# Heterogeneous graph attention layer followed by a gated relational graph convolution

A Trainium2 kernel in raw Bass, and a series of changes to it. Each change is traced through the code, then its result is given.

The kernel first builds key/value and query tables in DRAM, in seven steps of four 121-node tiles, the last step holding two. For the `kvT` and `q` jobs PE multiplies, ACT keeps the high part and DVE the low part; `tab` jobs alternate between ACT and DVE, and SP stores the staged tiles. After `tables_over` come 26 rounds in which Pool gathers table rows by edge and the other engines compute attention, messages and gates, and then a second pass of 26 rounds writes the output. Each engine runs its own program, ordered against the others only by counting semaphores such as `t_filled`, `t_act`, `t_dve`, `t_stored` and `q_stored`. The buffers of `l_life` reuse the bytes of the closed stack `t_life`.

## The inputs

The reference program's inputs, by name, type and shape:

~~~text
x: float32 [3125, 256]
src: int32 [50000]
dst: int32 [50000]
edge_type_16: int32 [50000]
edge_type_5: int32 [50000]
edge_weight1: float32 [50000, 1]
node_type_3: int32 [3125]
L0_gnn_Wk: float32 [3, 256, 256]
L0_gnn_Wq: float32 [3, 256, 256]
L0_gnn_Wv: float32 [3, 256, 256]
L0_gnn_Ratt: float32 [5, 8, 32, 32]
L0_gnn_Rmsg: float32 [5, 8, 32, 32]
L0_gnn_pri: float32 [5, 8]
L0_gnn_Wa: float32 [3, 256, 256]
L0_gnn_skip: float32 [3]
L1_gnn_weight: float32 [16, 256, 256]
L1_gnn_gate_weight: float32 [16, 256, 1]
~~~

## The kernel

This version passes the check below. Parts that the changes do not touch are left out, as marked.

~~~python
from contextlib import ExitStack
import concourse.bass as bass
from concourse import mybir
F32 = mybir.dt.float32
F32R = mybir.dt.float32r
I32 = mybir.dt.int32
ALU = mybir.AluOpType
ACT = mybir.ActivationFunctionType
AX = mybir.AxisListType
P = 128
C = 256
HALVES = C // P
H, D = 8, 32
NT, ET, RT = 3, 5, 16
N, E = 3125, 50000
NODES = 121
ROUNDS = -(-N // NODES)
U = 16
G, GU = 4, 4
ROUND_EDGES = P * U
EPAD = E + ROUND_EDGES
COUNT_COLS = -(-E // P)
FAR = 1 << 20
BIG = 1e30
ROW = 2 * C + H
SUPER = 4
STEPS = -(-ROUNDS // SUPER)
TILES = STEPS * SUPER
NPAD = TILES * NODES
EPS = 1e-5
CHUNKS = RT // 2
QB = U // 2 // 2
MB = CHUNKS // 2
META = STEPS - 1
EARLY = 4
LAST = ROUNDS // 2 - 1
PARTS = 4
WINDOWS = -(-E // ROUND_EDGES)
EDGES = WINDOWS * ROUND_EDGES
FIELDS = 6
LB = 4
TABS = 6
QUADS = (ROUNDS - 2) // LB
def take(eng, sem, value):
    eng.wait_ge(sem, value)
    eng.sem_clear(sem)
class Round:
    def __init__(self, eng, i, par, again=False):
        self.eng, self.i, self.par = eng, i, par
        self.tile = 2 * i + (par - ROUNDS if again else par)
        self.number = 2 * i + par
        self.done = 2 * i + (par + 1)
        self.before = 2 * i + (par - 1)
        self.first = isinstance(i, int) and self.number == 0
        self.final = isinstance(i, int) and self.number == ROUNDS - 1
    @property
    def older(self):
        return None if isinstance(self.i, int) and self.i == 0 else Round(self.eng, self.i - 1, self.par)
    def nth(self, n, k):
        return self.i * (2 * n) + (self.par * n + k)
    def loads(self, n):
        return self.i * (16 * n) + 16 * n
    def stores_before(self):
        return self.i * 32 + 16 * self.par
    def stores(self):
        return self.i * 32 + 16 * (self.par + 1)
    def last(self):
        return Round(self.eng, self.i, 0) if self.par else Round(self.eng, self.i - 1, 1)
    def next(self):
        return Round(self.eng, self.i, 1) if self.par == 0 else Round(self.eng, self.i + 1, 0)
class Turn:
    def __init__(self, eng, i, q):
        self.eng, self.i, self.q, self.par = eng, i, q, q % 2
        self.number = i * LB + (q - 2)
        self.done = i * LB + (q - 1)
        self.again = i * LB + (q - 5)
        self.used = i * 128 + (128 if q >= 2 else 0)
    @property
    def refills(self):
        return not (isinstance(self.i, int) and self.number < LB)
    def loads(self, n):
        return self.i * (32 * n) + 16 * n * (self.q // 2)
    def stores_before(self):
        return self.i * (16 * LB) + 16 * (self.q - 2)
    def ahead(self):
        return Turn(self.eng, self.i, self.q + 2) if self.q < 2 else Turn(self.eng, self.i + 1, self.q - 2)
def turns(eng, body):
    for q in (2, 3):
        body(Turn(eng, 0, q))
# ... lines 90 to 96 left out
def settle(eng, sem):
    eng.wait_ge(sem, 1)
def wait(eng, sem, value):
    if not (isinstance(value, int) and value <= 0):
        eng.wait_ge(sem, value)
def build(nc, x, nt_rows, rec, dst_lines, norm, dst_grid, Wk, Wq, Wv, Ratt, Rmsg, pri, Wa, skip, Wr, gate_w, out):
    ktab = nc.dram_tensor("kv_table", [ROUNDS * NODES * ET, 2 * C], F32).ap()
    qtab = nc.dram_tensor("query_table", [ROUNDS * NODES, 2 * C], F32).ap()
    x1tab = nc.dram_tensor("x1_table", [ROUNDS * NODES, C], F32).ap()
    mtab = nc.dram_tensor("message_table", [ROUNDS * NODES * RT, C], F32).ap()
    ktab_n = ktab.rearrange("(n r) c -> n (r c)", r=ET)
    mtab_n = mtab.rearrange("(n r) c -> n (r c)", r=RT)
    scores_d, maxima_d, weights_d = (nc.dram_tensor(n, [H, EDGES], F32).ap()
                                     for n in ("scores_all", "maxima_all", "weights_all"))
    ctx = ExitStack()
    with ctx:
        def sb(name, shape, dt=F32, life=ctx):
            return life.enter_context(nc.sbuf_tensor(name, shape, dt))
        def sem(name):
            return ctx.enter_context(nc.semaphore(name))
        def sems(name, n):
            return [sem(f"{name}{k}") for k in range(n)]
# ... lines 119 to 152 left out
        SN = SUPER * NODES
        with ExitStack() as t_life:
            def tsb(name, shape, dt=F32):
                return sb(name, shape, dt, t_life)
            w_r = tsb("w_r", [P, 2, 3, NT, HALVES, C], F32R)
            grid_i = tsb("grid_i", [P, COUNT_COLS], I32)
            x_all = tsb("x_all", [NODES, TILES + SUPER, C])
            rel_r = tsb("rel_r", [P, 2, 2, HALVES, ET, P], F32R)
            xm = tsb("xm", [NODES, NT, SUPER, C])
            kvT_r = tsb("kvT_r", [P, 2, 2, HALVES, SN], F32R)
            with ExitStack() as first_life:
                w_in = sb("w_in", [P, 3, NT, HALVES, C], F32, first_life)
                rel = sb("rel", [P, 2, HALVES, ET, P], F32, first_life)
            tstage = tsb("tstage", [NODES, 2, ET, 2 * C])
            qstage_r = tsb("qstage_r", [NODES, SUPER, 2, C], F32R)
            recs = tsb("recs", [P, ROUNDS, U, FIELDS], I32)
            cell = tsb("cell", [P, 2, ROUNDS, U])
            grid_f = tsb("grid_f", [P, COUNT_COLS])
            grid_o = tsb("grid_o", [P, COUNT_COLS])
            cnt = tsb("cnt", [P, ROUNDS])
            pris = tsb("pris", [P, HALVES, ET])
            nt_i = tsb("nt_i", [P, TILES], I32)
            skips = tsb("skips", [P, NT])
            xmT_r = tsb("xmT_r", [P, 2, NT, HALVES, SN], F32R)
            same = tsb("same", [P, ROUNDS, 2, U])
            line = tsb("line", [P, 2, ROUNDS * U])
        with ExitStack() as l_life:
            def lsb(name, shape, dt=F32):
                return sb(name, shape, dt, l_life)
            xb = lsb("xb", [NODES, 2, C])
            x1 = lsb("x1", [NODES, 2, C])
            z = lsb("z", [NODES, C])
            kv = lsb("kv", [P, 2, U, ROW])
            with ExitStack() as m_life:
                def msb(name, shape, dt=F32):
                    return sb(name, shape, dt, m_life)
                wr_r = msb("wr_r", [P, 2, HALVES, RT, C], F32R)
                mstage = msb("mstage", [NODES, 2, RT // PARTS, C])
# ... lines 191 to 194 left out
                S = msb("S", [P, H, U])
                masks = msb("masks", [P, 2, H, U])
                m2 = masks
                FB = msb("FB", [P, 2, H, U])
# ... lines 199 to 214 left out
        g_local = S[:, 0, :]
        g_acc = carry_room[:NODES, 0:C + H]
        g_lines = kv[:, :, :, :].rearrange("p b u c -> p (b u c)")
        RW = ROUND_EDGES
        g_val, g_mask, g_run = (g_lines[:H, k * (RW + 1):(k + 1) * (RW + 1)] for k in range(3))
        g_here, g_beside, g_score = (g_lines[:H, 3 * (RW + 1) + k * RW:3 * (RW + 1) + (k + 1) * RW] for k in range(3))
        g_here, g_beside = g_here.bitcast(I32), g_beside.bitcast(I32)
        bank = [ctx.enter_context(nc.psum_tensor(f"bank{k}", [P, 512], F32)) for k in range(8)]
        b_x1T = bank[5][:, C:C + HALVES * NODES]
        b_ends = bank[2][:H, 0:2 * P]
        b_gate = bank[5][:NODES, 0:RT]
        b_l = (bank[0], bank[1], bank[2], bank[4])
        b_qe, b_ohT, b_agg, b_tmp, b_out, b_m = bank[0:2], bank[2], bank[3], bank[4], bank[5], bank[6:8]
        ld_grid, ld_x, ld_wa, ld_wr, ld_gw, ld_rel, ld_small, ld_rec = (sem(n) for n in (
            "ld_grid", "ld_x", "ld_wa", "ld_wr", "ld_gw", "ld_rel", "ld_small", "ld_rec"))
        ld_types = sem("ld_types")
        ld_x0, ld_w, w_high, w_low = sem("ld_x0"), sems("ld_w", 3), sem("w_high"), sem("w_low")
        rel_high, rel_low, wr_high, wr_low, gw_high, gw_low = (sem(n) for n in (
            "rel_high", "rel_low", "wr_high", "wr_low", "gw_high", "gw_low"))
        const_ready, zeroed, rel_ready, ident_high = (sem(n) for n in (
# ... lines 235 to 272 left out
        g_in, g_idx, g_rows, g_landed, g_scored, g_stored, g_out, g_less, g_exp, g_weighted, g_summed, g_next, g_link = (
            sem("g_" + n) for n in ("in", "idx", "rows", "landed", "scored", "stored", "out", "less", "exp",
                                    "weighted", "summed", "next", "link"))
        block = ctx.enter_context(nc.Block())
        PASSES = ((0, 0), (0, 1), (1, 0))
        class Plan:
            def __init__(self, tiles, last=False):
                self.width = tiles * NODES
                queries = [("q", t) for t in range(tiles)]
                tables = [[("tab", t, q) for q in range(TABS)] for t in range(tiles)]
                self.jobs = ([("kvT", k, h) for k in range(2) for h in range(HALVES)]
                             + (sum(tables, []) + queries if last else
                                tables[0] + queries[0:2] + tables[1] + queries[2:4] + tables[2] + tables[3]))
                act = [k for k in range(len(self.jobs)) if self.on_act(k)]
                dve = [k for k in range(len(self.jobs)) if self.on_dve(k)]
                self.nth_on_act = {k: n + 1 for n, k in enumerate(act)}
                self.nth_on_dve = {k: n + 1 for n, k in enumerate(dve)}
                self.turns = {} if last else {len(self.jobs) - 2 * NX + 2 * n: n for n in range(NX)}
            def on_act(self, k):
                kind = self.jobs[k]
                return kind[0] != "tab" or (kind[1] + kind[2]) % 2 == 0
            def on_dve(self, k):
                return self.jobs[k][0] != "tab" or not self.on_act(k)
            def last_of_tile(self, nth, t):
                return max(n for k, n in nth.items() if self.jobs[k][:2] == ("tab", t))
            def query(self, nth, t):
                return nth[self.jobs.index(("q", t))]
        TURNS = [(t, h) for t in range(NT) for h in range(HALVES)]
        NX = len(TURNS)
        LEFT = ROUNDS - (STEPS - 1) * SUPER
        full, final = Plan(SUPER), Plan(LEFT, last=True)
        NJ, NA, ND, JB = len(full.jobs), len(full.nth_on_act), len(full.nth_on_dve), 6
        def rounds(eng, body):
            for par in range(2):
                body(Round(eng, 0, par))
            with eng.Fori(1, LAST) as i:
                for par in range(2):
                    body(Round(eng, i, par))
            for par in range(2):
                body(Round(eng, LAST, par))
        def general(eng):
            eng.wait_ge(l_out, 16 * ROUNDS)
            eng.wait_ge(overfull_ready, 1)
            return eng.If(eng.value_load(overfull[0:1, 0:1], min_val=0, max_val=E) > 0)
        def tiles(eng, body):
            with eng.Fori(ROUNDS // 2, ROUNDS) as i:
                for par in range(2):
                    body(Round(eng, i, par, again=True))
        def table_part(eng, s, job, b):
            _, t, q = job
            st = tstage[:NODES, t % 2, :, :]
            eng.wait_ge(t_stored[t % 2], s * 32 + 16 * (t // 2))
            if q < 4:
                return st[:, 0:3, q * P:(q + 1) * P], b[:NODES, 0:3 * P].rearrange("p (r n) -> p r n", r=3)
# ... lines 327 to 330 left out
        def _(sp):
# ... lines 332 to 335 left out
            x_tiles = x.rearrange("(j p) c -> p j c", p=NODES)
            sp.dma_start(x_all[:, 0:SUPER, :], x_tiles[:, 0:SUPER, :]).then_inc(ld_x0, 16)
            for k, w in enumerate((Wk, Wv, Wq)):
                sp.dma_start(w_in[:, k, :, :, :], w.rearrange("t (h p) n -> p t h n", p=P)).then_inc(ld_w[k], 16)
            sp.dma_start(grid_i[:, :], dst_grid).then_inc(ld_grid, 16)
            sp.wait_ge(zeroed, 1)
            for k, r in enumerate((Ratt, Rmsg)):
                for h in range(H):
                    q = D * (h % 4)
                    sp.dma_start(rel[q:q + D, k, h // 4, :, q:q + D],
                                 r[:, h].rearrange("r d f -> d r f")).then_inc(ld_rel, 16)
            for h in range(H):
                q = D * (h % 4)
                sp.dma_start(pris[q:q + D, h // 4, :], pri[h:h + 1, :].to_broadcast([D, ET])).then_inc(ld_rel, 16)
            sp.dma_start(x_all[:, SUPER:TILES, :], x_tiles[:, SUPER:, :]).then_inc(ld_x, 16)
            def store_table(s, plan, t, to):
                sp.wait_ge(t_act, s * NA + plan.last_of_tile(plan.nth_on_act, t))
                sp.wait_ge(t_dve, s * ND + plan.last_of_tile(plan.nth_on_dve, t))
                sp.dma_start(to, tstage[:, t % 2, :, :].rearrange("p r c -> p (r c)")).then_inc(t_stored[t % 2], 16)
            def store_queries(s, plan, t, to):
                sp.wait_ge(t_act, s * NA + plan.query(plan.nth_on_act, t))
                sp.wait_ge(t_dve, s * ND + plan.query(plan.nth_on_dve, t))
                sp.dma_start(to, qstage_r[:, t, :, :].rearrange("p k c -> p (k c)").bitcast(F32)).then_inc(q_stored[t % 2], 16)
            def store_tables(s):
                def nodes(t):
                    return bass.ds(s * SN + (t - SUPER) * NODES, NODES)
                for t in range(SUPER):
                    store_table(s, full, t, ktab_n[nodes(t), :])
                    if t < 2:
                        for q in (2 * t, 2 * t + 1):
                            store_queries(s, full, q, qtab[nodes(q), :])
            with sp.Fori(1, STEPS) as s:
                store_tables(s)
            done = STEPS * SN - SN
            for t in range(LEFT):
                store_table(STEPS, final, t, ktab_n[done + t * NODES:done + (t + 1) * NODES, :])
            for t in range(LEFT):
                store_queries(STEPS, final, t, qtab[done + t * NODES:done + (t + 1) * NODES, :])
            for k in range(2):
                sp.wait_ge(q_stored[k], 16 * (ROUNDS // 2 + 2))
            sp.wait_ge(tables_over, 1)
            def load(r):
                wait(sp, qe_used[1], r.nth(QB, -QB))
                sp.dma_start(qb_r[:, r.par, :, :].rearrange("p k c -> p (k c)").bitcast(F32),
                             qtab[bass.ds(r.number * NODES, NODES), :]).then_inc(q_loaded[r.par], 16)
                wait(sp, xs_ready, r.before)
                sp.dma_start(xb[:NODES, r.par, :], x[bass.ds(r.number * NODES, NODES), :]).then_inc(x_loaded[r.par], 16)
            def store_x1(f):
                sp.wait_ge(x1_ready, f.done)
                sp.dma_start(x1tab[bass.ds(f.tile * NODES, NODES), :], x1[:NODES, f.par, :]).then_inc(x1_stored, 16)
            def store_messages(f):
                for b in range(PARTS):
# ... lines 388 to 405 left out
            def l1(r):
                wait(sp, l_z, r.before)
                sp.dma_start(xb[:NODES, r.par, :], x1tab[bass.ds(r.number * NODES, NODES), :]).then_inc(l_x[r.par], 16)
                if not r.first:
                    last(r.last())
            def last(f):
                sp.wait_ge(l_y, f.done)
                sp.dma_start(out[bass.ds(f.tile * NODES, NODES), :], x1[:NODES, f.par, :]).then_inc(l_out, 16)
            rounds(sp, l1)
            last(Round(sp, LAST, 1))
            with general(sp):
                def window(w):
                    return bass.ds(w * ROUND_EDGES, ROUND_EDGES)
                def load_records(w):
                    sp.dma_start(g_rec_w, rec[window(w), :].rearrange("(p u) f -> p u f", p=P)).then_inc(g_in, 16)
                def store_line(table, w, line):
                    sp.dma_start(table[:, window(w)], line).then_inc(g_stored, 16)
                    take(sp, g_stored, 16)
                def load_neighbours(w, side):
                    for k, to in ((0, g_here), (side, g_beside)):
                        sp.dma_start(to, dst_lines[k:k + 1, window(w)].to_broadcast([H, ROUND_EDGES])
                                     ).then_inc(g_in, 16)
# ... lines 428 to 444 left out
                for h in range(HALVES):
                    sp.dma_start(wr[:, h, :, :], Wr[:, h * P:(h + 1) * P, :].rearrange("r p n -> p r n")).then_inc(ld_wa, 16)
                def tile0(f):
                    sp.dma_start(xb[:NODES, f.par, :], x[bass.ds(f.tile * NODES, NODES), :]).then_inc(x_loaded[f.par], 16)
                    with sp.Fori(0, WINDOWS) as w:
                        load_records(w)
# ... lines 451 to 456 left out
                def tile1(f):
                    sp.dma_start(xb[:NODES, f.par, :], x1tab[bass.ds(f.tile * NODES, NODES), :]).then_inc(l_x[f.par], 16)
                    with sp.Fori(0, WINDOWS) as w:
                        load_records(w)
# ... lines 461 to 466 left out
        def _(pool):
            pool.memset(rel[:, :, :, :, :], 0.0).then_inc(zeroed, 1)
            pool.memset(ident[:, :], 0.0).then_inc(pool_step, 1)
            pool.memset(ones[:, :], 1.0)
# ... lines 471 to 479 left out
            pool.affine_select(out=ident[:, :], in_=ident[:, :], compare_op=ALU.not_equal, fill=1.0,
                               base=0, pattern=[[-1, P]], channel_multiplier=1).then_inc(const_ready, 1)
            pool.dma_start(skips[:, :], skip.rearrange("(a t) -> a t", a=1).to_broadcast([P, NT])).then_inc(ld_small, 16)
            pool.dma_start(gw[:, :, :], gate_w.rearrange("(h p) r -> p h r", p=P)).then_inc(ld_gw, 16)
            pool.wait_ge(starts_ready, 1)
            with pool.Fori(0, ROUNDS) as j:
                s = pool.value_load(starts[0:1, bass.ds(j, 1)], min_val=0, max_val=E)
                pool.dma_start(recs[:, bass.ds(j, 1), :, :].rearrange("p j u f -> p (j u f)"),
                             rec[bass.ds(s, ROUND_EDGES), :].rearrange("(p u) f -> p (u f)", p=P)).then_inc(ld_rec, 16)
                pool.dma_start(norms[:, bass.ds(j, 1), :].rearrange("p j u -> p (j u)"),
                             norm[bass.ds(s, ROUND_EDGES)].rearrange("(p u) -> p u", p=P)).then_inc(ld_rec, 16)
            pool.wait_ge(xm_ready, STEPS)
            for h in range(HALVES):
                pool.dma_start(wr[:, h, :, :], Wr[:, h * P:(h + 1) * P, :].rearrange("r p n -> p r n")).then_inc(ld_wr, 16)
            pool.wait_ge(tables_over, 1)
            pool.memset(carry[:, 0, 0:1], -BIG)
            pool.memset(carry[:, 1, P:P + 1], -BIG).then_inc(carry_ends, 1)
            def gather(pair):
                for par in range(2):
                    settle(pool, const_ready)
                    if isinstance(pair, int) and par == 1:
                        pool.wait_ge(wr_low, HALVES)
                    pool.wait_ge(idx_ready[par], pair)
                    for u in range(U):
                        pool.indirect_dma_start(kv[:, par, u, 0:2 * C], None, ktab,
                                                bass.IndirectOffsetOnAxis(ap=idx[:, par, u:u + 1], axis=0)
                                                ).then_inc(kv_landed[par][u // GU], 16)
# ... lines 507 to 543 left out
        def _(pe):
# ... lines 545 to 547 left out
            def turn_x(s, n):
                t, h = TURNS[n]
                b = bank[6 + n % 2]
                if n == 0:
                    pe.wait_ge(xm_ready, s)
                wait(pe, x_low, (s - 1) * NX + (n - 1))
                for q in range(SUPER):
                    last = nc.tensor.transpose(b[:, q * NODES:(q + 1) * NODES],
# ... lines 556 to 559 left out
            def weights(k):
                pe.wait_ge(w_high, k + 1)
                pe.wait_ge(w_low, k + 1)
            def table_step(s, plan=full, first=False):
                pe.wait_ge(x_high, s * NX)
                pe.wait_ge(x_low, s * NX)
                for k, job in enumerate(plan.jobs):
                    if k in plan.turns:
                        turn_x(s + 1, plan.turns[k])
                    b = bank[k % JB]
                    before, of, there = (s, plan, k - JB) if k >= JB else (s - 1, full, max(j for j in range(NJ) if j % JB == k))
                    if of.on_dve(there):
                        pe.wait_ge(t_dve, before * ND + of.nth_on_dve[there])
                    else:
                        pe.wait_ge(t_act, before * NA + of.nth_on_act[there])
                    if job[0] == "kvT":
                        _, kk, ho = job
                        if first and ho == 0:
                            weights(kk)
                        terms = [(w_r[:, a, kk, t, h, ho * P:(ho + 1) * P], xmT_r[:, c, t, h, 0:plan.width])
                                 for t in range(NT) for h in range(HALVES) for a, c in PASSES]
                        for n, (lhsT, rhs) in enumerate(terms):
                            last = mm(b[:, 0:plan.width], lhsT, rhs, start=(n == 0), stop=(n == len(terms) - 1))
                    elif job[0] == "q":
                        o = slice(job[1] * NODES, (job[1] + 1) * NODES)
                        if first and job[1] == 0:
                            weights(2)
                        terms = [(xmT_r[:, a, t, h, o], w_r[:, c, 2, t, h, :])
                                 for t in range(NT) for h in range(HALVES) for a, c in PASSES]
                        for n, (lhsT, rhs) in enumerate(terms):
                            last = mm(b[:NODES, 0:C], lhsT, rhs, start=(n == 0), stop=(n == len(terms) - 1))
                    else:
                        _, t, q = job
                        o = slice(t * NODES, (t + 1) * NODES)
                        if (t, q) == (0, 0):
                            if first:
                                pe.wait_ge(rel_high, 1)
                                pe.wait_ge(rel_low, 1)
                            last_kv = plan.jobs.index(("kvT", 1, HALVES - 1))
                            pe.wait_ge(t_act, s * NA + plan.nth_on_act[last_kv])
                            pe.wait_ge(t_dve, s * ND + plan.nth_on_dve[last_kv])
                        if q < 4:
                            kk, h = q // 2, q % 2
                            for n, (a, c) in enumerate(PASSES):
                                last = mm(b[:NODES, 0:3 * P], kvT_r[:, a, kk, h, o], rel_r[:, c, kk, h, 0:3, :],
                                          start=(n == 0), stop=(n == 2))
                        else:
                            kk = q - 4
                            for h in range(HALVES):
                                for n, (a, c) in enumerate(PASSES):
                                    last = mm(b[:NODES, h * C:(h + 1) * C], kvT_r[:, a, kk, h, o],
                                              rel_r[:, c, kk, h, 3:5, :], start=(n == 0), stop=(n == 2))
                    last.then_inc(t_filled, 1)
            table_step(1, first=True)
            pe.wait_ge(counted, ROUNDS)
            pe.wait_ge(t_act, 2 * NA)
            pe.wait_ge(t_dve, 2 * ND)
            mm(bank[0][0:1, 0:ROUNDS], ones[:, :], cnt[:, :], start=True, stop=True).then_inc(cnt_summed, 1)
            pe.wait_ge(starts_ready, 1)
            with pe.Fori(2, STEPS) as s:
                table_step(s)
            table_step(STEPS, final)
            pe.wait_ge(tables_over, 1)
            pe.wait_ge(gw_high, 1)
            pe.wait_ge(gw_low, 1)
# ... lines 625 to 708 left out
            def l0(r):
                f = None if r.first else r.last()
                def messages(*chunks):
                    if r.older:
                        for c in chunks:
                            message(r.older, c)
# ... lines 715 to 726 left out
                if r.first:
                    pe.wait_ge(wr_high, HALVES)
                    pe.wait_ge(wr_low, HALVES)
                messages(2, 3)
                turn_back(r)
# ... lines 732 to 788 left out
            with general(pe):
                def sum_windows(hot, rows):
                    with pe.Fori(0, WINDOWS):
# ... lines 792 to 795 left out
                        last.then_inc(g_summed, 1)
                pe.wait_ge(wr_high, 2 * HALVES)
                pe.wait_ge(wr_low, 2 * HALVES)
                def tile0(f):
                    sum_windows(lambda u: onehot_r[:, 0, u, :].bitcast(F32), slice(C, ROW))
# ... lines 801 to 810 left out
        def _(act):
# ... lines 812 to 817 left out
            def keep_xT(s, n):
                t, h = TURNS[n]
                act.wait_ge(x_filled, (s - 1) * NX + (n + 1))
                a(xmT_r[:, 0, t, h, :], bank[6 + n % 2][:, 0:SN], ACT.Copy).then_inc(x_high, 1)
            def keep_weights(k):
                act.wait_ge(ld_w[k], 16)
                a(w_r[:, 0, k, :, :, :], w_in[:, k, :, :, :], ACT.Copy).then_inc(w_high, 1)
            keep_weights(0)
            for n in range(NX):
# ... lines 827 to 830 left out
            a(alpha[:, :], skips[:, :], ACT.Exp, scale=-1.0).then_inc(alpha_exp, 1)
            act.wait_ge(const_ready, 1)
            a(ident_r[:, :], ident[:, :], ACT.Copy).then_inc(ident_high, 1)
            act.wait_ge(ld_gw, 16)
            a(gw_r[:, 0, :, :], gw[:, :, :], ACT.Copy).then_inc(gw_high, 1)
            act.wait_ge(rel_ready, HALVES)
            a(rel_r[:, 0, :, :, :, :], rel[:, :, :, :, :], ACT.Copy).then_inc(rel_high, 1)
            act.wait_ge(w_low, 3)
            act.wait_ge(rel_low, 1)
            def table_step(s, plan=full):
                for k, job in enumerate(plan.jobs):
                    if k in plan.turns:
                        keep_xT(s + 1, plan.turns[k])
                    if not plan.on_act(k):
                        continue
                    act.wait_ge(t_filled, s * NJ + (k + 1))
                    b = bank[k % JB]
                    if job[0] == "kvT":
                        o, i = kvT_r[:, 0, job[1], job[2], 0:plan.width], b[:, 0:plan.width]
                    elif job[0] == "q":
                        t = job[1]
                        act.wait_ge(q_stored[t % 2], s * 32)
                        o, i = qstage_r[:, t, 0, :], b[:NODES, 0:C]
                    else:
                        o, i = table_part(act, s, job, b)
                    a(o, i, ACT.Copy).then_inc(t_act, 1)
            with act.Fori(1, STEPS) as s:
                table_step(s)
            table_step(STEPS, final)
            act.wait_ge(tables_over, 1)
            def spread_masks(r):
                wait(act, d_ready, r.number)
                j = bass.ds(r.number, 1)
                a(masks[:, :, :, :], edge_mask[:, j, :, :].rearrange("p j k u -> p (j k) u").unsqueeze(2)
                  .broadcast_to([P, 2, H, U]), ACT.Copy)
                a(gsum[:, :, :], ends[:, j, :].rearrange("p j k -> p (j k)").unsqueeze(2)
                  .broadcast_to([P, 2, H]), ACT.Copy).then_inc(masks_ready, 1)
            def keep_onehotT(r, g):
                act.wait_ge(ohT_filled[g], r.done)
                a(onehotT_r[:, g * GU:(g + 1) * GU, :], b_ohT[:NODES, :].rearrange("p (a b) -> p a b", a=GU),
                  ACT.Copy).then_inc(ohT_ready[g], 1)
            def keep_hT(f, h):
                act.wait_ge(hT_filled[h], f.done)
                a(hmT[:, h, :, :], b_tmp[:, 0:NT * NODES].rearrange("p (t n) -> p t n", t=NT),
                  ACT.Copy).then_inc(hT_ready[h], 1)
            def residual(f):
                act.wait_ge(x_loaded[f.par], f.loads(1))
                wait(act, x1_ready, f.number)
                a(z[:, :], xb[:NODES, f.par, :], ACT.Copy,
                  scale=keep[:NODES, bass.ds(f.tile, 1)]).then_inc(xs_ready, 1)
            def deviation(f):
                act.wait_ge(mv_ready, f.done)
# ... lines 883 to 885 left out
            def keep_x1T(f):
                act.wait_ge(x1T_filled, f.done)
                a(x1T_r[:, f.par, 0, :, :], b_x1T.rearrange("p (h n) -> p h n", h=HALVES),
                  ACT.Copy).then_inc(x1T_high, 1)
            def gate_exps(f):
                act.wait_ge(gate_psum, f.done)
                a(eg[:NODES, :], b_gate, ACT.Exp, scale=-1.0).then_inc(eg_ready, 1)
            def keep_message(f, c):
                b = c * PARTS // CHUNKS
                if c == 0:
                    act.wait_ge(gate_ready, f.done)
                if c % (CHUNKS // PARTS) == 0:
                    if b < 2:
                        act.wait_ge(m_stored[b + 2], f.stores_before() + 16)
                    else:
                        act.wait_ge(m_stored[b - 2], f.stores() + 16)
                act.wait_ge(m_filled[c % 2], f.nth(MB, c // 2 + 1))
                for k in range(2):
                    q = 2 * c + k
                    last = a(mstage[:, b % 2, q % (RT // PARTS), :], b_m[c % 2][:NODES, k * C:(k + 1) * C],
                             ACT.Copy, scale=gate[:NODES, f.par, q:q + 1])
                last.then_inc(m_evac[c % 2], 1)
            def keep_ends(r):
                act.wait_ge(ends_turned, r.done)
                a(ends_in, b_ends.rearrange("p (k n) -> p k n", k=2), ACT.Copy).then_inc(ends_kept, 1)
            def exps(r):
                act.wait_ge(d_ready, r.done)
                a(kv[:, r.par, :, 2 * C:ROW], S[:, :, :].rearrange("p h u -> p u h"), ACT.Exp).then_inc(ex_ready, 1)
# ... lines 914 to 916 left out
                def messages(*chunks):
                    if r.older:
                        for c in chunks:
                            keep_message(r.older, c)
# ... lines 921 to 941 left out
                    keep_x1T(f)
                messages(5)
                if n:
                    keep_onehotT(n, 2)
                if f:
                    gate_exps(f)
                if n:
                    keep_onehotT(n, 3)
                messages(6, 7)
            act.wait_ge(ld_wr, 16 * HALVES)
            for g in range(G):
                keep_onehotT(Round(act, 0, 0), g)
                if g % 2 == 0:
                    a(wr_r[:, 0, g // 2, :, :], wr[:, g // 2, :, :], ACT.Copy).then_inc(wr_high, 1)
            rounds(act, l0)
            o, f = Round(act, LAST, 0), Round(act, LAST, 1)
            keep_message(o, 0)
            keep_hT(f, 0)
            keep_message(o, 1)
            keep_hT(f, 1)
            residual(f)
            keep_message(o, 2)
            keep_message(o, 3)
# ... lines 965 to 973 left out
            def l1(f):
                act.wait_ge(l_mv, f.done)
                a(sd[:NODES, :], mv[:NODES, 1:2], ACT.Sqrt, bias=eps[:NODES, :]).then_inc(l_sd, 1)
            rounds(act, l1)
            with general(act):
# ... lines 979 to 981 left out
                for h in range(HALVES):
                    act.wait_ge(ld_wa, 16 * (1 + HALVES))
                    a(wr_r[:, 0, h, :, :], wr[:, h, :, :], ACT.Copy).then_inc(wr_high, 1)
                def tile0(f):
                    for h in range(HALVES):
# ... lines 987 to 996 left out
        def _(dve):
            v = nc.vector
            dve.sem_inc(t_dve, ND)
            def count(tiles):
                for j in tiles:
                    v.tensor_scalar(grid_o[:, :], grid_f[:, :], float(j * NODES), None, ALU.is_lt, ALU.add,
# ... lines 1003 to 1005 left out
            def link(ins):
                step[0] += 1
                ins.then_inc(meta_step, 1)
                dve.wait_ge(meta_step, step[0])
# ... lines 1010 to 1012 left out
            def mix():
# ... lines 1014 to 1019 left out
                v.tensor_scalar(keep[:NODES, :], keep[:NODES, :], -1.0, 2.0, ALU.mult, ALU.add).then_inc(mask_ready, 1)
            def low_part(o, i, high):
                return v.tensor_tensor(o, i, high.bitcast(F32), ALU.subtract)
            def make_xm(s):
# ... lines 1024 to 1029 left out
            def keep_xT_low(s, n):
                t, h = TURNS[n]
                dve.wait_ge(x_high, (s - 1) * NX + (n + 1))
                low_part(xmT_r[:, 1, t, h, :], bank[6 + n % 2][:, 0:SN], xmT_r[:, 0, t, h, :]).then_inc(x_low, 1)
            dve.wait_ge(ld_x0, 16)
            dve.wait_ge(const_ready, 1)
            make_xm(1)
            def weights_low(k):
                dve.wait_ge(w_high, k + 1)
                low_part(w_r[:, 1, k, :, :, :], w_in[:, k, :, :, :], w_r[:, 0, k, :, :, :]).then_inc(w_low, 1)
            weights_low(0)
            for n in range(NX):
# ... lines 1042 to 1049 left out
            dve.wait_ge(gw_high, 1)
            low_part(gw_r[:, 1, :, :], gw[:, :, :], gw_r[:, 0, :, :]).then_inc(gw_low, 1)
            dve.wait_ge(rel_high, 1)
            low_part(rel_r[:, 1, :, :, :, :], rel[:, :, :, :, :], rel_r[:, 0, :, :, :, :]).then_inc(rel_low, 1)
            mix()
            dve.wait_ge(ld_grid, 16)
# ... lines 1056 to 1058 left out
            dve.wait_ge(ld_x, 16)
            def table_step(s, plan=full, left=()):
                left = list(left)
                if plan is full:
                    dve.wait_ge(x_filled, s * NX)
                    make_xm(s + 1)
                for k, job in enumerate(plan.jobs):
                    if k in plan.turns:
                        keep_xT_low(s + 1, plan.turns[k])
                    if not plan.on_dve(k):
                        continue
                    count(left[:2])
                    left = left[2:]
                    b = bank[k % JB]
                    if job[0] == "tab":
                        dve.wait_ge(t_filled, s * NJ + (k + 1))
                        o, i = table_part(dve, s, job, b)
                        v.tensor_copy(o, i).then_inc(t_dve, 1)
                        continue
                    dve.wait_ge(t_act, s * NA + plan.nth_on_act[k])
                    if job[0] == "kvT":
                        parts, i = [kvT_r[:, part, job[1], job[2], 0:plan.width] for part in range(2)], b[:, 0:plan.width]
                    else:
                        parts, i = [qstage_r[:, job[1], part, :] for part in range(2)], b[:NODES, 0:C]
                    low_part(parts[1], i, parts[0]).then_inc(t_dve, 1)
            table_step(1, left=range(EARLY, ROUNDS))
            dve.wait_ge(cnt_summed, 1)
            v.tensor_copy(starts[:, :], bank[0][0:1, 0:ROUNDS]).then_inc(starts_ready, 1)
            dve.wait_ge(starts_ready, 1)
            v.tensor_scalar(fill[:, ROUNDS - 1:], starts[:, ROUNDS - 1:], -1.0, float(E), ALU.mult, ALU.add)
# ... lines 1089 to 1111 left out
                    link(v.tensor_tensor_scan(line[:, 1, ::-1], c[:, ::-1], line[:, 0, ::-1], 0.0, ALU.add, ALU.min))
                link(v.tensor_copy(reach[:, :, k, :], line[:, 1, :].rearrange("p (j u) -> p j u", u=U)))
            link(v.tensor_copy(ends[:, :, 0], reach[:, :, 0, U - 1]))
            link(v.tensor_copy(ends[:, :, 1], reach[:, :, 1, 0]))
            for k, types in enumerate((ET, RT)):
                link(v.scalar_tensor_tensor(rows[:, k, :, :], field(0), float(types), field(1 + k), ALU.mult, ALU.add))
            with dve.Fori(META, STEPS) as s:
                table_step(s)
            table_step(STEPS, final)
            for k in range(2):
                dve.wait_ge(t_stored[k], 16 * (ROUNDS // 2 + 2))
            dve.wait_ge(x_low, STEPS * NX)
            dve.wait_ge(ident_high, 1)
            v.memset(den[:, :], 1.0).then_inc(tables_over, 1)
            def row_index(r):
                v.tensor_copy(idx[:, r.par, :], rows[:, 0, bass.ds(r.number, 1), :].rearrange("p j u -> p (j u)")
                              ).then_inc(idx_ready[r.par], 1)
            def make_onehot(r):
                d = dstl[:, bass.ds(r.number, 1), :].rearrange("p j u -> p (j u)").unsqueeze(2).broadcast_to([P, U, NODES])
                v.tensor_tensor(onehot_r[:, r.par, :, :], iota_n[:, :].unsqueeze(1).broadcast_to([P, U, NODES]), d,
                                ALU.is_equal).then_inc(oh_ready, 1)
# ... lines 1133 to 1177 left out
            def keep_x1T_low(f):
                dve.wait_ge(x1T_high, f.done)
                low_part(x1T_r[:, f.par, 1, :, :], b_x1T.rearrange("p (h n) -> p h n", h=HALVES),
                         x1T_r[:, f.par, 0, :, :]).then_inc(x1T_low, 1)
            def make_gates(f):
                dve.wait_ge(eg_ready, f.done)
                v.tensor_scalar_add(eg1[:NODES, :], eg[:NODES, :], 1.0).then_inc(eg1_ready, 1)
                dve.wait_ge(eg1_ready, f.done)
                v.reciprocal(gate[:NODES, f.par, :], eg1[:NODES, :]).then_inc(gate_ready, 1)
# ... lines 1187 to 1236 left out
                    norm_rows(f)
                softmax_less(r)
                weigh(r)
                if f:
                    keep_x1T_low(f)
            row_index(Round(dve, 0, 0))
            row_index(Round(dve, 0, 1))
            make_onehot(Round(dve, 0, 0))
            dve.wait_ge(carry_ends, 1)
            for h in range(HALVES):
                dve.wait_ge(wr_high, h + 1)
                low_part(wr_r[:, 1, h, :, :], wr[:, h, :, :], wr_r[:, 0, h, :, :]).then_inc(wr_low, 1)
            rounds(dve, l0)
            f = Round(dve, LAST, 1)
            make_gates(Round(dve, LAST, 0))
            normalise(f)
            stats(f)
            norm_rows(f)
            keep_x1T_low(f)
            make_gates(f)
            def finish(f, sums=None):
# ... lines 1258 to 1283 left out
            def l1(r):
                if not (isinstance(r.i, int) and r.number + 2 >= ROUNDS):
                    weigh_onehot(r.ahead())
                finish(r)
# ... lines 1288 to 1292 left out
            with general(dve):
                def step_on(ins):
                    ins.then_inc(g_link, 1)
                    take(dve, g_link, 1)
# ... lines 1297 to 1310 left out
                def segment_masks(at):
                    m = g_mask[:, at:at + RW]
                    step_on(v.tensor_tensor(m, g_here, g_beside, ALU.is_equal))
                    step_on(v.tensor_scalar(m, m, -1.0, BIG, ALU.add, ALU.mult))
# ... lines 1315 to 1329 left out
                for h in range(HALVES):
                    dve.wait_ge(wr_high, HALVES + h + 1)
                    low_part(wr_r[:, 1, h, :, :], wr[:, h, :, :], wr_r[:, 0, h, :, :]).then_inc(wr_low, 1)
                def begin(tile, hot, field, types):
                    take(dve, g_in, 2 * 16)
# ... lines 1335 to 1338 left out
                def add_window(width):
                    take(dve, g_summed, 1)
                    step_on(v.tensor_tensor(g_acc[:, 0:width], g_acc[:, 0:width], b_agg[:NODES, 0:width], ALU.add))
                    dve.sem_inc(g_next, 1)
# ... lines 1343 to 1375 left out
def kernel(**inputs):
# ... lines 1377 to 1407 left out
    for name, a in arrays.items():
        sent[f"in_{name}"] = np.ascontiguousarray(a)
        args[name] = nc.dram_tensor(f"in_{name}", a.shape, mybir.dt.from_np(a.dtype), kind="ExternalInput").ap()
    out = nc.dram_tensor("out", (ROUNDS * NODES, C), F32, kind="ExternalOutput").ap()
# ... lines 1412 to 1415 left out
~~~

## The check

Each version is built for the chip and then run in the instruction-level simulator with its race detector on. The run must end, and the outputs must be finite and agree with the reference within bounds. A version can fail by a data race (a PSUM bank conflict among them), a semaphore race, a deadlock, NaN or inf, wrong values, a read of memory that it has not written, or a refusal by the build. The simulator fills memory that was never written with NaN and refuses most reads of bytes that still belong to an earlier tile.

## Change 1, to the kernel above

This one passes the check and is taken as given; a later change starts from it.

~~~diff
--- before.py
+++ after.py
@@ -160,11 +160,6 @@
             rel_r = tsb("rel_r", [P, 2, 2, HALVES, ET, P], F32R)
             xm = tsb("xm", [NODES, NT, SUPER, C])
             kvT_r = tsb("kvT_r", [P, 2, 2, HALVES, SN], F32R)
-            with ExitStack() as first_life:
-                w_in = sb("w_in", [P, 3, NT, HALVES, C], F32, first_life)
-                rel = sb("rel", [P, 2, HALVES, ET, P], F32, first_life)
-            tstage = tsb("tstage", [NODES, 2, ET, 2 * C])
-            qstage_r = tsb("qstage_r", [NODES, SUPER, 2, C], F32R)
             recs = tsb("recs", [P, ROUNDS, U, FIELDS], I32)
             cell = tsb("cell", [P, 2, ROUNDS, U])
             grid_f = tsb("grid_f", [P, COUNT_COLS])
@@ -173,9 +168,14 @@
             pris = tsb("pris", [P, HALVES, ET])
             nt_i = tsb("nt_i", [P, TILES], I32)
             skips = tsb("skips", [P, NT])
-            xmT_r = tsb("xmT_r", [P, 2, NT, HALVES, SN], F32R)
             same = tsb("same", [P, ROUNDS, 2, U])
             line = tsb("line", [P, 2, ROUNDS * U])
+            with ExitStack() as first_life:
+                w_in = sb("w_in", [P, 3, NT, HALVES, C], F32, first_life)
+                rel = sb("rel", [P, 2, HALVES, ET, P], F32, first_life)
+            qstage_r = tsb("qstage_r", [NODES, SUPER, 2, C], F32R)
+            tstage = tsb("tstage", [NODES, 2, ET, 2 * C])
+            xmT_r = tsb("xmT_r", [P, 2, NT, HALVES, SN], F32R)
         with ExitStack() as l_life:
             def lsb(name, shape, dt=F32):
                 return sb(name, shape, dt, l_life)
@@ -491,7 +491,9 @@
             pool.wait_ge(xm_ready, STEPS)
             for h in range(HALVES):
                 pool.dma_start(wr[:, h, :, :], Wr[:, h * P:(h + 1) * P, :].rearrange("r p n -> p r n")).then_inc(ld_wr, 16)
-            pool.wait_ge(tables_over, 1)
+            for k in range(2):
+                pool.wait_ge(t_stored[k], 16 * (ROUNDS // 2 + 2))
+            pool.wait_ge(t_dve, STEPS * ND + len(final.nth_on_dve))
             pool.memset(carry[:, 0, 0:1], -BIG)
             pool.memset(carry[:, 1, P:P + 1], -BIG).then_inc(carry_ends, 1)
             def gather(pair):
@@ -837,12 +839,17 @@
             a(rel_r[:, 0, :, :, :, :], rel[:, :, :, :, :], ACT.Copy).then_inc(rel_high, 1)
             act.wait_ge(w_low, 3)
             act.wait_ge(rel_low, 1)
+            def keep_relations(h):
+                act.wait_ge(ld_wr, 16 * HALVES)
+                a(wr_r[:, 0, h, :, :], wr[:, h, :, :], ACT.Copy).then_inc(wr_high, 1)
             def table_step(s, plan=full):
                 for k, job in enumerate(plan.jobs):
                     if k in plan.turns:
                         keep_xT(s + 1, plan.turns[k])
                     if not plan.on_act(k):
                         continue
+                    if plan is final and job == ("q", 0):
+                        keep_relations(0)
                     act.wait_ge(t_filled, s * NJ + (k + 1))
                     b = bank[k % JB]
                     if job[0] == "kvT":
@@ -857,6 +864,7 @@
             with act.Fori(1, STEPS) as s:
                 table_step(s)
             table_step(STEPS, final)
+            keep_relations(1)
             act.wait_ge(tables_over, 1)
             def spread_masks(r):
                 wait(act, d_ready, r.number)
@@ -948,11 +956,8 @@
                 if n:
                     keep_onehotT(n, 3)
                 messages(6, 7)
-            act.wait_ge(ld_wr, 16 * HALVES)
             for g in range(G):
                 keep_onehotT(Round(act, 0, 0), g)
-                if g % 2 == 0:
-                    a(wr_r[:, 0, g // 2, :, :], wr[:, g // 2, :, :], ACT.Copy).then_inc(wr_high, 1)
             rounds(act, l0)
             o, f = Round(act, LAST, 0), Round(act, LAST, 1)
             keep_message(o, 0)
@@ -1118,6 +1123,9 @@
             with dve.Fori(META, STEPS) as s:
                 table_step(s)
             table_step(STEPS, final)
+            for h in range(HALVES):
+                dve.wait_ge(wr_high, h + 1)
+                low_part(wr_r[:, 1, h, :, :], wr[:, h, :, :], wr_r[:, 0, h, :, :]).then_inc(wr_low, 1)
             for k in range(2):
                 dve.wait_ge(t_stored[k], 16 * (ROUNDS // 2 + 2))
             dve.wait_ge(x_low, STEPS * NX)
@@ -1243,9 +1251,6 @@
             row_index(Round(dve, 0, 1))
             make_onehot(Round(dve, 0, 0))
             dve.wait_ge(carry_ends, 1)
-            for h in range(HALVES):
-                dve.wait_ge(wr_high, h + 1)
-                low_part(wr_r[:, 1, h, :, :], wr[:, h, :, :], wr_r[:, 0, h, :, :]).then_inc(wr_low, 1)
             rounds(dve, l0)
             f = Round(dve, LAST, 1)
             make_gates(Round(dve, LAST, 0))
~~~

## Change 2, to the kernel above

~~~diff
--- before.py
+++ after.py
@@ -279,15 +279,14 @@
             def __init__(self, tiles, last=False):
                 self.width = tiles * NODES
                 queries = [("q", t) for t in range(tiles)]
-                tables = [[("tab", t, q) for q in range(TABS)] for t in range(tiles)]
+                tables = [("tab", t, q) for t in range(tiles) for q in range(TABS)]
                 self.jobs = ([("kvT", k, h) for k in range(2) for h in range(HALVES)]
-                             + (sum(tables, []) + queries if last else
-                                tables[0] + queries[0:2] + tables[1] + queries[2:4] + tables[2] + tables[3]))
+                             + (tables + queries if last else queries + tables))
                 act = [k for k in range(len(self.jobs)) if self.on_act(k)]
                 dve = [k for k in range(len(self.jobs)) if self.on_dve(k)]
                 self.nth_on_act = {k: n + 1 for n, k in enumerate(act)}
                 self.nth_on_dve = {k: n + 1 for n, k in enumerate(dve)}
-                self.turns = {} if last else {len(self.jobs) - 2 * NX + 2 * n: n for n in range(NX)}
+                self.turns = {} if last else {len(self.jobs) - 18 + 3 * n: n for n in range(NX)}
             def on_act(self, k):
                 kind = self.jobs[k]
                 return kind[0] != "tab" or (kind[1] + kind[2]) % 2 == 0
@@ -1120,6 +1119,7 @@
             table_step(STEPS, final)
             for k in range(2):
                 dve.wait_ge(t_stored[k], 16 * (ROUNDS // 2 + 2))
+                dve.wait_ge(q_stored[k], 16 * (ROUNDS // 2 + 2))
             dve.wait_ge(x_low, STEPS * NX)
             dve.wait_ge(ident_high, 1)
             v.memset(den[:, :], 1.0).then_inc(tables_over, 1)
~~~

The change puts all query jobs before the table jobs in full plans, respaces `turns`, and makes DVE await `q_stored` before `tables_over`. Two things are to be checked: whether `keep_xT` and `keep_xT_low` overwrite `xmT_r` only after the step's last `kvT` and `q` matmuls have read it, and whether the `q_stored` waits protect `qstage_r` without a cycle against SP's unchanged store order.

In a full plan the `kvT` jobs are k = 0 to 3, the `q` jobs 4 to 7 and the `tab` jobs 8 to 31; only the first eight read `xmT_r`. The turns fall at 14, 17 and so on to 29. ACT copies every `kvT` and `q` job, so before position 14 it has passed `act.wait_ge(t_filled, s * NJ + (k + 1))` with k = 7. The Trainium skill's page "TensorE: Matmul & The Clock Gate" states that matmuls complete in program order. So `keep_xT` writes after the last read, and `keep_xT_low` waits for that copy's `x_high`.

ACT writes `qstage_r[:, t, 0, :]` after `act.wait_ge(q_stored[t % 2], s * 32)`, and DVE's low part follows ACT's `t_act`. Each full step adds two stores of 16 per parity, and SP issues them from that step's jobs alone. Tiles 2 and 3 need tables 0 and 1 stored, which precede them in SP's order. Counted from the 32 that step 1 presupposes, the final stores reach 32 + 192 + 16 = 240; they need only `t_act` and `t_dve` at 152, before SP awaits `tables_over`. No circle forms.

Verdict: it passes the check.

Result: the version passed the check.

## Change 3, on top of change 2

~~~diff
--- before.py
+++ after.py
@@ -286,7 +286,7 @@
                 dve = [k for k in range(len(self.jobs)) if self.on_dve(k)]
                 self.nth_on_act = {k: n + 1 for n, k in enumerate(act)}
                 self.nth_on_dve = {k: n + 1 for n, k in enumerate(dve)}
-                self.turns = {} if last else {len(self.jobs) - 18 + 3 * n: n for n in range(NX)}
+                self.turns = {} if last else {len(self.jobs) - 2 * NX + 2 * n: n for n in range(NX)}
             def on_act(self, k):
                 kind = self.jobs[k]
                 return kind[0] != "tab" or (kind[1] + kind[2]) % 2 == 0
@@ -347,31 +347,27 @@
                 q = D * (h % 4)
                 sp.dma_start(pris[q:q + D, h // 4, :], pri[h:h + 1, :].to_broadcast([D, ET])).then_inc(ld_rel, 16)
             sp.dma_start(x_all[:, SUPER:TILES, :], x_tiles[:, SUPER:, :]).then_inc(ld_x, 16)
-            def store_table(s, plan, t, to):
-                sp.wait_ge(t_act, s * NA + plan.last_of_tile(plan.nth_on_act, t))
-                sp.wait_ge(t_dve, s * ND + plan.last_of_tile(plan.nth_on_dve, t))
-                sp.dma_start(to, tstage[:, t % 2, :, :].rearrange("p r c -> p (r c)")).then_inc(t_stored[t % 2], 16)
-            def store_queries(s, plan, t, to):
-                sp.wait_ge(t_act, s * NA + plan.query(plan.nth_on_act, t))
-                sp.wait_ge(t_dve, s * ND + plan.query(plan.nth_on_dve, t))
-                sp.dma_start(to, qstage_r[:, t, :, :].rearrange("p k c -> p (k c)").bitcast(F32)).then_inc(q_stored[t % 2], 16)
-            def store_tables(s):
-                def nodes(t):
-                    return bass.ds(s * SN + (t - SUPER) * NODES, NODES)
-                for t in range(SUPER):
-                    store_table(s, full, t, ktab_n[nodes(t), :])
-                    if t < 2:
-                        for q in (2 * t, 2 * t + 1):
-                            store_queries(s, full, q, qtab[nodes(q), :])
+            def store_tables(s, plan, tiles):
+                for t in range(tiles):
+                    sp.wait_ge(t_act, s * NA + plan.last_of_tile(plan.nth_on_act, t))
+                    sp.dma_start(qtab[bass.ds(s * SN + (t - SUPER) * NODES, NODES), :],
+                                 qstage_r[:, t, :, :].rearrange("p k c -> p (k c)").bitcast(F32)).then_inc(q_stored[t % 2], 16)
+                    sp.wait_ge(t_dve, s * ND + plan.last_of_tile(plan.nth_on_dve, t))
+                    sp.dma_start(ktab_n[bass.ds(s * SN + (t - SUPER) * NODES, NODES), :],
+                                 tstage[:, t % 2, :, :].rearrange("p r c -> p (r c)")).then_inc(t_stored[t % 2], 16)
             with sp.Fori(1, STEPS) as s:
-                store_tables(s)
+                store_tables(s, full, SUPER)
             done = STEPS * SN - SN
             for t in range(LEFT):
-                store_table(STEPS, final, t, ktab_n[done + t * NODES:done + (t + 1) * NODES, :])
+                sp.wait_ge(t_act, STEPS * NA + final.last_of_tile(final.nth_on_act, t))
+                sp.wait_ge(t_dve, STEPS * ND + final.last_of_tile(final.nth_on_dve, t))
+                sp.dma_start(ktab_n[done + t * NODES:done + (t + 1) * NODES, :],
+                             tstage[:, t % 2, :, :].rearrange("p r c -> p (r c)")).then_inc(t_stored[t % 2], 16)
             for t in range(LEFT):
-                store_queries(STEPS, final, t, qtab[done + t * NODES:done + (t + 1) * NODES, :])
-            for k in range(2):
-                sp.wait_ge(q_stored[k], 16 * (ROUNDS // 2 + 2))
+                sp.wait_ge(t_act, STEPS * NA + final.query(final.nth_on_act, t))
+                sp.wait_ge(t_dve, STEPS * ND + final.query(final.nth_on_dve, t))
+                sp.dma_start(qtab[done + t * NODES:done + (t + 1) * NODES, :],
+                             qstage_r[:, t, :, :].rearrange("p k c -> p (k c)").bitcast(F32)).then_inc(q_stored[t % 2], 16)
             sp.wait_ge(tables_over, 1)
             def load(r):
                 wait(sp, qe_used[1], r.nth(QB, -QB))
~~~

The change respaces `turns`, rewrites SP's stores so each full-step query store's own wait is on `t_act` alone, and drops SP's final `q_stored` waits. Two things are to be checked: whether `t_act` at `last_of_tile` implies DVE's `low_part` into `qstage_r[:, t, 1, :]` is complete, and whether SP's `tables_over` wait orders every `qtab` store before `load` reads `qtab`.

In the full plan the `q` jobs are k = 4 to 7, numbers 5 to 8 on DVE. Tile 0's last ACT job is k = 12, copied after PE filled bank 12 % 6 = 0. PE fills it only once job 6 is drained: that is a query, so `of.on_dve(there)` holds and PE waits for `t_dve` at `s * ND` + 7, past tile 0's low part. Tiles 1 to 3 end on ACT at k = 19, 24 and 31, beyond job 13, for which PE waited on job 7 at `s * ND` + 8. So `t_act` at `last_of_tile` implies each `qstage_r[:, t, 1, :]`. The turns at 20 to 30 also stay behind the last `q` job.

Each parity of `q_stored` starts from the 32 that step 1 presupposes, gains 32 in each of six full steps and 16 in the final one: 240 in all. That total is reached only when every store has posted its full 16. DVE's `dve.wait_ge(q_stored[k], 16 * (ROUNDS // 2 + 2))` precedes `tables_over`, and `sp.wait_ge(tables_over, 1)` precedes `load`. Every `qtab` store therefore lands before it is read.

Verdict: it passes the check.

Result: the version passed the check.

## Change 4, on top of change 1

~~~diff
--- before.py
+++ after.py
@@ -491,9 +491,7 @@
             pool.wait_ge(xm_ready, STEPS)
             for h in range(HALVES):
                 pool.dma_start(wr[:, h, :, :], Wr[:, h * P:(h + 1) * P, :].rearrange("r p n -> p r n")).then_inc(ld_wr, 16)
-            for k in range(2):
-                pool.wait_ge(t_stored[k], 16 * (ROUNDS // 2 + 2))
-            pool.wait_ge(t_dve, STEPS * ND + len(final.nth_on_dve))
+            pool.wait_ge(tables_over, 1)
             pool.memset(carry[:, 0, 0:1], -BIG)
             pool.memset(carry[:, 1, P:P + 1], -BIG).then_inc(carry_ends, 1)
             def gather(pair):
~~~

The change makes Pool await `tables_over` instead of `t_stored` and `t_dve` before the `carry` memsets. Two things are to be checked: whether `tables_over` follows the last use of every buffer under `carry`'s bytes, and whether DVE can reach the `tables_over` increment, through its `wr_high` waits, without anything Pool issues after this wait.

The removed waits asked for both `t_stored` at 16 * (13 + 2) = 240 and `t_dve` at 7 * 20 + 12 = 152. DVE increments `tables_over` on `v.memset(den[:, :], 1.0)`, which follows its twelfth final job, the one that brings `t_dve` to 152, and its own waits for `t_stored[k]` at 240. One wait thus carries every edge of the three removed ones. `q_stored` at 240 belongs to neither set, but 224 is covered: ACT awaits it before the final `q` jobs. Against the two final `qstage_r` stores the memsets lose no edge, and the version it starts from is a passing one with the same buffers.

Before `tables_over` DVE waits for `wr_high` at 1 and 2. ACT supplies both, from `keep_relations(0)` ahead of the final `("q", 0)` and `keep_relations(1)` after the step, each behind `ld_wr` at 32. Pool issues those two `wr` loads above the replaced line, after `xm_ready` at 7. What Pool does later, such as `carry_ends`, is awaited by DVE only after `tables_over`, so no circle closes.

Verdict: it passes the check.

Result: the version passed the check.

## Change 5, to the kernel above

~~~diff
--- before.py
+++ after.py
@@ -491,7 +491,9 @@
             pool.wait_ge(xm_ready, STEPS)
             for h in range(HALVES):
                 pool.dma_start(wr[:, h, :, :], Wr[:, h * P:(h + 1) * P, :].rearrange("r p n -> p r n")).then_inc(ld_wr, 16)
-            pool.wait_ge(tables_over, 1)
+            for k in range(2):
+                pool.wait_ge(t_stored[k], 16 * (ROUNDS // 2 + 2))
+            pool.wait_ge(t_dve, STEPS * ND + len(final.nth_on_dve))
             pool.memset(carry[:, 0, 0:1], -BIG)
             pool.memset(carry[:, 1, P:P + 1], -BIG).then_inc(carry_ends, 1)
             def gather(pair):
~~~

The change makes Pool await both `t_stored` semaphores and the final `t_dve` count, instead of `tables_over`, before the `carry` memsets. Two things are to be checked: whether those counts follow the last use of every `t_life` buffer under `carry`'s bytes, and whether the waits inside `gather` alone keep its writes to `kv` behind the last uses of the buffers beneath.

The final plan has 18 jobs, 12 of them on DVE, so the new count is 7 * 20 + 12 = 152, DVE's last job of the final step, a `q` job. That job waited for ACT's copy, and ACT for `t_filled` at 7 * 32 + 18 = 242, so PE has finished with `w_r`, `rel_r`, `kvT_r` and `xmT_r`. `t_stored` at 240 on both parities closes the `tstage` stores. The `tables_over` increment stood behind the same two facts, plus `x_low` at 42, DVE's own count from step 6, and `ident_high`, which ACT raised before its table steps. The new waits imply both, so the memsets keep every edge they had against the buffers under `carry`. Neither count needs anything that Pool issues later.

`gather` writes `kv`, bytes 5,120 to 71,680 from the common start of `t_life` and `l_life`, over `w_r`, `grid_i`, `x_all` and the head of `rel_r`. It waits on `idx_ready[par]`, which `row_index` raises; DVE's first `row_index` follows the `tables_over` increment on its in-order queue. For `par == 1` the first gathers also await `wr_low` at 2, later still on DVE. The writes stay behind the last uses.

Verdict: it passes the check.

Result: the version passed the check.
